# A change to a kernel

A Trainium2 kernel in raw Bass. Each change is traced through the code before it is run; then its result is given, and at the end why.

## The inputs

From the reference program:

~~~python
kernel_name = 'mk_gps_d1_gnn_r8_d0a8af'
~~~

The reference program's inputs, by name, type and shape:

~~~text
x: float32 [6250, 256]
src: int32 [100000]
dst: int32 [100000]
edge_attr_18: float32 [100000, 18]
L0_gnn_Wqkv: float32 [256, 512]
L0_gnn_bqkv: float32 [512]
L0_gnn_Wk_rpe: float32 [18, 128]
L0_gnn_bk_rpe: float32 [128]
L0_gnn_Wq_rpe: float32 [18, 128]
L0_gnn_bq_rpe: float32 [128]
L0_mix_Wqkv: float32 [768, 256]
L0_mix_bqkv: float32 [768]
L0_mix_Wproj: float32 [256, 256]
L0_mix_bproj: float32 [256]
L0_mix_temperature: float32 [1, 8, 1, 1]
L0_ffn_Wr: float32 [256, 8]
L0_ffn_br: float32 [8]
L0_ffn_W1: float32 [8, 256, 256]
L0_ffn_b1: float32 [8, 256]
L0_ffn_g1: float32 [8, 256]
L0_ffn_be1: float32 [8, 256]
L0_ffn_m1: float32 [8, 256]
L0_ffn_v1: float32 [8, 256]
L0_ffn_W2: float32 [8, 256, 256]
L0_ffn_b2: float32 [8, 256]
L0_ffn_g2: float32 [8, 256]
L0_ffn_be2: float32 [8, 256]
L0_ffn_m2: float32 [8, 256]
L0_ffn_v2: float32 [8, 256]
L0_ffn_Wo: float32 [8, 256, 256]
L0_ffn_bo: float32 [8, 256]
~~~

## The kernel

This version passes the check below. Parts that the changes do not touch are left out, as marked.

~~~python
from contextlib import ExitStack
import numpy as np
import concourse.bass as bass
from concourse import mybir
F32 = mybir.dt.float32
BF16 = mybir.dt.bfloat16
I32 = mybir.dt.int32
F32R = mybir.dt.float32r
ALU = mybir.AluOpType
ACT = mybir.ActivationFunctionType
AX = mybir.AxisListType.X
ENG = mybir.EngineType
P = 128
N, D = 6250, 256
NB = 49
# ... lines 16 to 20 left out
CH = 8
STEPS = 104
SLOTS = CH * STEPS * P
REC = 32
# ... lines 25 to 31 left out
NE = 8
CB = 7
NEG = -1.0e38
MSCALE = float(MD) ** 0.25
C_ID, C_IOTA, C_BEFORE, C_AFTER = 0, 128, 256, 384
C_SEL = 512
C_P = C_SEL + 7 * 128
C_MASK = C_P + 1
C_TILE = C_MASK + NB
C_END = C_TILE + CH * STEPS
def constants():
# ... lines 43 to 50 left out
    for part in range(3):
        for dd in range(4):
            sel[part * MD + i, 0, dd * MD + i] = 1
            for j in range(4):
                sel[part * MD + (i + 4 * j + dd) % MD, 1 + j, dd * MD + i] = 1
        sel[part * MD + i, 5, i] = 1
        sel[part * MD + (i + 16) % MD, 6, i] = 1
        sel[part * MD + i, 6, MD + i] = 1
    sel[96, 5, MD:2 * MD + 1] = 1
    sel[96, 6, 2 * MD] = 1
    c[:, C_P] = r
# ... lines 62 to 69 left out
    def f32(self, *shape, dt=None):
        n = int(np.prod(shape))
        assert self.at + n <= self.end, (self.at, n, self.end)
        ap = self.arena[:, self.at:self.at + n]
        self.at += n
        if dt is not None:
            ap = ap.bitcast(dt)
        return split(ap, shape)
# ... lines 78 to 115 left out
def at_start(b, n):
    return isinstance(b, int) and b < n
def need(eng, sem, value):
    if isinstance(value, int) and value <= 0:
        return
    eng.wait_ge(sem, value)
# ... lines 122 to 125 left out
def one_hot_rows(k, dve, low, high, n):
    col = lambda row: k.cols[:, row, bass.ds(n * 8, 8)].rearrange("p (j o) -> p j o", o=1)
    dve.tensor_tensor(high, over(k.iota_b[:, 0:NB], (0, 8), (1, NB)), col(3).to_broadcast([P, 8, NB]), ALU.is_equal)
    return dve.tensor_tensor(low, over(k.iota_b, (0, 8), (1, P)), col(2).to_broadcast([P, 8, P]), ALU.is_equal)
def phase_setup(nc, k):
    w = Space(k.arena, k.WORK0, k.BIG2)
    lin, scol_i, tcol_i, half = (w.f32(ET, dt=I32) for _ in range(4))
    bias = w.f32(k.bias3.shape[1])
    rest, part2, part3 = w.f32(k.bias3.shape[1]), w.bf16(k.bias3.shape[1]), w.bf16(k.bias3.shape[1])
    kept = Space(k.arena, k.BIG2, k.MT0)
    slin, llin, k.blank = kept.f32(ET), kept.bf16(ET), kept.f32(BLANK, REC)
    with ExitStack() as ctx:
        s = sems(nc, k, "setup", "loaded low_row ints blanked stored consts bias parts moved")
# ... lines 139 to 142 left out
        def _(sp):
# ... lines 144 to 146 left out
            sp.dma_start(bias[0:1, 0:1280], k.node_bias).then_inc(s["bias"], 16)
            sp.dma_start(bias[0:1, 1280:], k.proj_bias).then_inc(s["bias"], 16)
            sp.dma_start(k.cst, k.consts).then_inc(s["consts"], 16)
# ... lines 150 to 154 left out
            sp.dma_start(k.row_lo.rearrange("(p c) -> p c", p=P), llin).then_inc(k.rows_stored, 16)
            sp.wait_ge(s["moved"], 32)
        @block.scalar
        def _(act):
            act.wait_ge(s["consts"], 16)
            act.copy(k.ident_b, k.cst[:, C_ID:C_ID + P])
            act.copy(k.iota_b, k.cst[:, C_IOTA:C_IOTA + P])
            act.copy(k.sel_b, split(k.cst[:, C_SEL:C_SEL + 7 * P], (7, P)))
        @block.vector
        def _(dve):
# ... lines 165 to 168 left out
            dve.wait_ge(s["bias"], 32)
            dve.tensor_copy(k.bias3[0:1, :], bias[0:1, :]).then_inc(s["parts"], 1)
            dve.wait_ge(s["parts"], 1)
            dve.tensor_tensor(rest[0:1, :], bias[0:1, :], k.bias3[0:1, :], ALU.subtract).then_inc(s["parts"], 1)
# ... lines 173 to 191 left out
def phase_nodes(nc, k):
# ... lines 193 to 204 left out
    with ExitStack() as ctx:
        s = sems(nc, k, "nodes", "passed weights set x_in0 x_in1 stats mean var root_v inv xn xT_ps xT proj gnn mixed "
                 "squared qpart v1 norm2 root_n clip recip factor normed split qT_ps qT "
# ... lines 208 to 213 left out
        def _(sp):
# ... lines 215 to 217 left out
            def default_records(first):
                sp.dma_start(k.records[bass.ds(first, BLANK * P), :].rearrange("(p r) f -> p r f", p=P),
# ... lines 220 to 245 left out
        def _(pe):
# ... lines 247 to 253 left out
            def project(b, u):
                pe.wait_ge(s["xT"], b + 1)
                need(pe, s["mixed"], 3 * b)
                for bank, wt, c0, n, at in ((1, wg, 0, 512, 0), (2, wm, 0, 512, 512), (3, wm, 512, 256, 1024)):
                    for c in range(2):
                        pe.matmul(ps[:, bank, 0:n], xT[:, u, c, :], wt[:, c, c0:c0 + n],
                                  start=(c == 0), stop=False)
                    mm = pe.matmul(ps[:, bank, 0:n], k.ones_b[0:3, :], k.bias3[0:3, at:at + n],
                                   start=False, stop=True)
                mm.then_inc(s["proj"], 1)
# ... lines 264 to 272 left out
            for b, u in blocks(pe):
# ... lines 274 to 278 left out
                if not at_start(b, 1):
                    histogram(b - 1, 1 - u)
                    project(b - 1, 1 - u)
                if not at_start(b, 2):
                    queries_T(b - 2, u)
            histogram(NB - 1, 0)
            project(NB - 1, 0)
# ... lines 286 to 288 left out
        def _(act):
# ... lines 290 to 296 left out
            def keep(b, u):
                act.wait_ge(s["proj"], b + 1)
# ... lines 299 to 302 left out
                act.activation(mix[:, u, 0:8], split(ps[:, 2, 0:D], (8, MD)), ACT.Copy,
                               scale=MSCALE).then_inc(s["mixed"], 1)
# ... lines 305 to 312 left out
            for b, u in blocks(act):
                act.wait_ge(s["xT_ps"], b + 1)
                need(act, s["proj"], b - 1)
# ... lines 316 to 318 left out
                if not at_start(b, 2):
                    root_of_norms(b - 2, u)
                if not at_start(b, 1):
                    keep(b - 1, 1 - u)
                if not at_start(b, 2):
# ... lines 324 to 329 left out
        def _(dve):
# ... lines 331 to 342 left out
            def layer_norm(b, u):
# ... lines 344 to 347 left out
                dve.tensor_scalar(xn[:, u, :], xb[:, u, :], stat[:, u, 6:7], stat[:, u, 10:11],
                                  ALU.subtract, ALU.mult).then_inc(s["xn"], 1)
            def attention_inputs(b, u):
                first = at_start(b, 2)
                q = k.qtab[:, bass.ds(b, 1)].rearrange("p o t d -> p (o t) d")
                dve.wait_ge(s["gnn"], b + 1)
                dve.tensor_scalar(qs[:, u, :], gnn[:, u, 0:P], GD ** -0.5, None, ALU.mult).then_inc(s["qpart"], 1)
                dve.wait_ge(s["mixed"], 3 * b + 3)
                if not first:
                    dve.wait_ge(w_out[u], 8 * (b - u))
                mask = k.cst[:, bass.ds(C_MASK + b, 1)]
                dve.tensor_scalar(v1[:, u, :, 1:33], mix[:, u, 16:24], mask, None, ALU.mult).then_inc(s["v1"], 1)
                dve.tensor_scalar(v1[:, u, :, 0:1], split(ones[:, 0:MH], (MH, 1)), mask, None,
                                  ALU.mult).then_inc(s["v1"], 1)
# ... lines 362 to 372 left out
                dve.reciprocal(nrm[:, u, 3], nrm[:, u, 2]).then_inc(s["recip"], 1)
                dve.wait_ge(s["qpart"], 5 * b + 4)
                dve.tensor_tensor(q[:, 2], rest[:, u, :], q[:, 1], ALU.subtract).then_inc(s["qpart"], 1)
                dve.wait_ge(s["recip"], b + 1)
                dve.scalar_tensor_tensor(nrm[:, u, 4], nrm[:, u, 3], MSCALE, factor, ALU.mult,
                                         ALU.mult).then_inc(s["factor"], 1)
                dve.wait_ge(s["factor"], b + 1)
                if not first:
                    dve.wait_ge(e_out[u], 8 * (b - u))
                fac = nrm[:, u, 4]
                dve.tensor_tensor(qn[:, u], mix[:, u, 0:8], over(fac, (1, 8), (0, MD)),
                                  ALU.mult).then_inc(s["normed"], 1)
                fk = nrm[:, u, 4, 8:16]
                dve.tensor_tensor(kext[:, u, :, 0:32], mix[:, u, 8:16], over(fk, (1, 8), (0, 32)),
                                  ALU.mult).then_inc(s["normed"], 1)
                dve.tensor_tensor(kext[:, u, :, 32:48], mix[:, u, 8:16, 0:16], over(fk, (1, 8), (0, 16)),
                                  ALU.mult).then_inc(s["normed"], 1)
# ... lines 390 to 406 left out
            for b, u in blocks(dve):
# ... lines 408 to 412 left out
                if not at_start(b, 2):
# ... lines 414 to 418 left out
def phase_kv_sums(nc, k):
# ... lines 420 to 425 left out
    with ExitStack() as ctx:
        s = sems(nc, k, "kv", "set in0 in1 pairs lin used summed copied turned")
# ... lines 428 to 438 left out
        def _(dve):
# ... lines 440 to 443 left out
            for b, u in blocks(dve):
                dve.wait_ge(arrived[u], 16 * (b - u) + 32)
                for half in (0, 1):
                    need(dve, s["used"], 2 * b + half - 1)
                    a = kext[:, u, 4 * half:4 * half + 4]
                    dve.tensor_tensor(over(kk[:, half], (PAIRS, 4), (MD, ND), (1, MD)),
                                      over(a, (48, 4), (0, ND), (1, MD)),
                                      over(a, (48, 4), (1, ND), (1, MD)), ALU.mult).then_inc(s["pairs"], 1)
        @block.tensor
        def _(pe):
# ... lines 454 to 459 left out
            for b, u in blocks(pe):
                for half in (0, 1):
                    pe.wait_ge(s["pairs"], 2 * b + half + 1)
                    pe.wait_ge(s["lin"], 2 * b + half + 1)
                    for j in range(4):
                        h = 4 * half + j
                        hp, side = h // 2, 64 * (h % 2)
                        pe.matmul(ps[side:side + 33, hp, :], v1[:, u, h, :], kk[:, half, j, 0:512],
                                  start=False, stop=False, skip_group_check=True)
                        mm = pe.matmul(ps[side:side + 33, 4, 65 * hp:65 * hp + 65], v1[:, u, h, :],
# ... lines 470 to 478 left out
        def _(act):
# ... lines 480 to 482 left out
                    need(act, s["used"], 2 * b + half - 1)
                    act.copy(over(kk[:, half, 0, 544:], (PAIRS, 4), (1, MD)),
                             kext[:, u, 4 * half:4 * half + 4, 0:32]).then_inc(s["lin"], 1)
            act.wait_ge(s["used"], 2 * NB)
            for side in (0, 64):
                r = slice(side, side + 33)
                for hp in range(4):
                    act.mul(sums[r, hp, 0:32], ps[r, hp, 0:32], 0.5)
                    act.copy(sums[r, hp, 32:512], ps[r, hp, 32:512])
                    act.mul(sums[r, hp, 512:544], ps[r, 4, 65 * hp:65 * hp + 32], 0.5)
                    act.mul(sums[r, hp, 544:576], ps[r, 4, 65 * hp + 32:65 * hp + 64], MSCALE ** 2)
                    last = act.mul(sums[r, hp, 576:577], ps[r, 4, 65 * hp + 64:65 * hp + 65], MSCALE ** 4)
            last.then_inc(s["copied"], 1)
            act.wait_ge(s["turned"], 1)
            for bank in range(5):
                for side in (0, 1):
                    src = split(ps[:, bank, :], (4, P))[:, :, 64 * side:64 * side + 33]
                    dst = k.mt[:, 4 * bank:4 * bank + 4, side, :]
                    act.copy(dst[:, :, 32 * side:32 * side + 32], src[:, :, 1:33])
                    act.copy(dst[:, :, 64 + 32 * side:96 + 32 * side], src[:, :, 0:1].to_broadcast([P, 4, 32]))
def phase_starts(nc, k):
    w = Space(k.arena, k.WORK0, k.COLS0)
    ones, one_b = w.f32(P), w.bf16(P)
    tot, count, tiles, ends, first = w.f32(NB), w.f32(NB, dt=I32), w.f32(NB), w.f32(NB), w.f32(NB)
    whole = w.f32(NB, dt=I32)
    end_col, after = w.f32(2), w.bf16(CH * STEPS)
    half = CH * STEPS // 2
    ps = k.ps
    with ExitStack() as ctx:
        s = sems(nc, k, "starts", "set sums turned col after blocks d")
        block = ctx.enter_context(nc.Block())
        @block.tensor
        def _(pe):
            pe.wait_ge(s["set"], 1)
            pe.matmul(ps[:, 1, 0:NB], ones, k.start, start=True, stop=True)
            pe.matmul(ps[:, 2, 0:NB], k.cst[:, C_AFTER:C_AFTER + P], k.start, start=True,
                      stop=True).then_inc(s["sums"], 1)
            pe.wait_ge(s["d"], 5)
            pe.transpose(ps[0:NB, 3, 0:P], ends, k.ident).then_inc(s["turned"], 1)
            pe.wait_ge(s["after"], 1)
            for c in range(2):
                mm = pe.matmul(ps[0:1, 4 + c, 0:half], one_b[0:NB, 0:1], after[0:NB, c * half:(c + 1) * half],
                               start=True, stop=True)
            mm.then_inc(s["blocks"], 1)
        @block.vector
        def _(dve):
            done = 0
            def then(ins):
                nonlocal done
                done += 1
                ins.then_inc(s["d"], 1)
                dve.wait_ge(s["d"], done)
            dve.memset(one_b, 1.0)
            dve.memset(ones, 1.0).then_inc(s["set"], 1)
            dve.wait_ge(s["sums"], 1)
            then(dve.tensor_scalar(tot, ps[:, 1, 0:NB], float(P - 1), None, ALU.add))
            then(dve.tensor_copy(count, tot))
            then(dve.tensor_scalar(whole, count, 7, None, ALU.arith_shift_right))
            then(dve.tensor_copy(tiles, whole))
            then(dve.tensor_tensor_scan(ends, ones[:, 0:NB], tiles, 0.0, ALU.mult, ALU.add))
            then(dve.tensor_tensor(first, ends, tiles, ALU.subtract))
            then(dve.scalar_tensor_tensor(k.start, first, float(P), ps[:, 2, 0:NB], ALU.mult, ALU.add))
            dve.wait_ge(s["turned"], 1)
            dve.tensor_copy(end_col[0:NB, 0:1], ps[0:NB, 3, 0:1]).then_inc(s["col"], 1)
            dve.wait_ge(s["col"], 1)
            dve.tensor_scalar(after[0:NB, :], k.cst[0:NB, C_TILE:C_END], end_col[0:NB, 0:1], None,
                              ALU.is_ge).then_inc(s["after"], 1)
            dve.wait_ge(s["blocks"], 1)
            for c in range(2):
                dve.tensor_scalar(k.blocks[0:1, c * half:(c + 1) * half], ps[0:1, 4 + c, 0:half], float(NB - 1),
                                  None, ALU.min)
def phase_mix_scatter(nc, k):
    w = Space(k.arena, k.WORK0, k.MT0)
    wp = w.f32(4, D)
    qT = w.bf16(2, 4, P)
    a_sb = w.f32(2, 2, 4 * P)
    qq = w.f32(2, 5, 4 * P)
    xb, y, yT, xo, rn = w.f32(2, D), w.f32(4, P), w.f32(4, P), w.f32(2, D), w.f32(4, P)
    row_s, row_lo = w.f32(2, 8 * P), w.bf16(2, 8 * P)
    low_T, low, high = w.f32(2, 8, P), w.bf16(2, 8, P), w.bf16(2, 8, NB)
# ... lines 563 to 569 stand in the diff
        s = sems(nc, k, "mix", "weights q_in0 q_in1 x_in0 x_in1 a_ps a4_ps b_ps a_sb a4_sb qq y y_sb recip yT "
# ... lines 571 to 577 stand in the diff
        block = ctx.enter_context(nc.Block())
        @block.sync
        def _(sp):
            sp.dma_start(wp[0:64], k.proj_w).then_inc(s["weights"], 16)
            sp.wait_ge(e["set"], 1)
            sp.wait_ge(k.rows_stored, 32)
            for b, u in blocks(sp):
# ... lines 585 to 590 stand in the diff
                                 ).then_inc(rows[half], 16)
                    need(sp, stored[2 * u + half], 64 * (b - u))
                    sp.dma_start(rec[:, 2 * u + half, :, 0:R_ONE], k.attr[:, bass.ds(n * 8, 8), :]
                                 ).then_inc(attr[2 * u + half], 16)
                    need(sp, s["qq"], 5 * n - 5)
                    sp.dma_start(qT[0:97, half],
                                 k.qT_rows[bass.ds(b * 97, 97), 512 * half:512 * half + 512].rearrange(
                                     "p (h n) -> p h n", h=4)).then_inc(q_in[half], 16)
                need(sp, s["xo"], b - 1)
# ... lines 600 to 605 stand in the diff
            pool.wait_ge(k.blanks_stored, 16 * (SLOTS // (BLANK * P)))
            for b, u in blocks(pool):
                for half in (0, 1):
                    v = 2 * u + half
                    pool.wait_ge(attr[v], 8 * (b - u) + 16)
                    pool.wait_ge(e["fields"], 2 * b + half + 1)
                    pool.wait_ge(e["slots"], 2 * b + half + 1)
                    pool.sem_inc(e["passed"])
                    for j in range(8):
# ... lines 615 to 622 stand in the diff
                n = (NB + 1 - u) // 2
                pool.wait_ge(out[u], 16 * n)
                pool.wait_ge(stored[2 * u], 128 * n)
                pool.wait_ge(stored[2 * u + 1], 128 * n)
        @block.tensor
        def _(pe):
            def sum_head(b, half, j):
                n = 2 * b + half
                if j == 0:
                    pe.wait_ge(s["qq"], 5 * n + 5)
                    if half == 0:
                        need(pe, s["y_sb"], b)
                hp, side = (4 * half + j) // 2, j % 2
                for g in range(5):
                    r = slice(0, P) if g < 4 else slice(0, 65)
                    mm = pe.matmul(ps[:, 4, hp * P:(hp + 1) * P], k.mt[r, 5 * hp + g, side, :],
                                   qq[r, half, g, j * P:(j + 1) * P], start=(g == 0 and side == 0),
                                   stop=(g == 4 and side == 1))
# ... lines 641 to 647 stand in the diff
                pe.matmul(ps[:, 5, 0:D], k.ones_b[0:3, :], k.bias3[0:3, 1280:], start=False,
                          stop=True).then_inc(s["proj"], 1)
            def count(n, u, part):
                for j in range(8):
                    c0, m = (j + 1, 7 - j) if part == 0 else (0, j + 1)
                    if m:
                        mm = pe.matmul(ps[:, 6, c0 * NB:(c0 + m) * NB], low[:, u, j, :],
                                       over(high[:, u, j, :], (0, m), (1, NB)), start=False, stop=False,
                                       skip_group_check=True)
                return mm
            def count_own(n, u):
                pe.wait_ge(e["hot"], n + 1)
                count(n, u, 0).then_inc(e["count"], 1)
# ... lines 661 to 666 stand in the diff
                                   start=True, stop=True)
                mm.then_inc(e["looked"], 1)
            pe.matmul(ps[:, 6, 0:8 * NB], k.ident, over(k.start, (0, 8), (1, NB)), start=True, stop=False,
                      skip_group_check=True)
            def first_factors(b, half):
                n = 2 * b + half
                q = qT[0:97, half].rearrange("p h n -> p (h n)")
                pe.wait_ge(q_in[half], 16 * (b + 1))
                need(pe, s["a_sb"], n)
                pe.matmul(ps[:, 0, :], k.sel_b[0:97, 0, :], q, start=True, stop=True).then_inc(s["a_ps"], 1)
                need(pe, s["a4_sb"], n)
                pe.matmul(ps[0:65, 1, :], k.sel_b[0:97, 5, 0:65], q, start=True,
                          stop=True).then_inc(s["a4_ps"], 1)
            pe.wait_ge(s["weights"], 16)
            first_factors(0, 0)
            for b, _ in blocks(pe):
                first = at_start(b, 1)
                for half in (0, 1):
                    n = 2 * b + half
                    q = qT[0:97, half].rearrange("p h n -> p (h n)")
                    for g in range(5):
                        m = 5 * half + g
                        need(pe, s["qq"], 10 * b + m - 1)
                        if g < 4:
                            pe.matmul(ps[:, 2 + m % 2, :], k.sel_b[0:97, 1 + g, :], q, start=True,
                                      stop=True).then_inc(s["b_ps"], 1)
                        else:
                            pe.matmul(ps[0:65, 2 + m % 2, :], k.sel_b[0:97, 6, 0:65], q, start=True,
                                      stop=True).then_inc(s["b_ps"], 1)
                        if g >= 1:
                            if half == 1:
                                sum_head(b, 0, g - 1)
                            elif not first:
                                sum_head(b - 1, 1, g - 1)
                        if g in (0, 2) and not (first and n == 0):
# ... lines 702 to 714 stand in the diff
                act.wait_ge(e["count"], n + 1)
                need(act, e["looked"], n - 1)
                act.copy(table[:, u], split(ps[:, 6, 0:8 * NB], (8, NB))).then_inc(e["table"], 1)
            def first_factors(n, half):
                act.wait_ge(s["a_ps"], n + 1)
                need(act, s["qq"], 5 * n - 5)
                act.copy(a_sb[:, half, 0], ps[:, 0, :]).then_inc(s["a_sb"], 1)
                act.wait_ge(s["a4_ps"], n + 1)
# ... lines 723 to 730 stand in the diff
                for half in (0, 1):
                    n = 2 * b + half
                    if not at_start(n, 1):
                        tables(n - 1, 1 - half)
                    if not (isinstance(b, int) and n == LAST):
# ... lines 736 to 741 stand in the diff
                             k.cols[:, 0:3, bass.ds(n * 8, 8)]).then_inc(e["fields"], 1)
            keep_sums(NB - 1)
            tables(LAST, 1)
        @block.vector
        def _(dve):
            def divide(b, part):
# ... lines 748 to 758 stand in the diff
                if not at_start(b, 2):
                    dve.wait_ge(out[u], 8 * (b - u))
                dve.tensor_tensor(xo[:, u, :], ps[:, 5, 0:D], xb[:, u, :], ALU.add).then_inc(s["xo"], 1)
            def one_hot(b, u, part):
# ... lines 763 to 772 stand in the diff
                    for j in range(4 * part - 8, 4 * part - 4):
                        last = dve.scalar_tensor_tensor(junk_e[:, j, :], row_s[:, u, j * P:(j + 1) * P],
                                                        k.cols[:, 1, bass.ds(n * 8 + j, 1)],
                                                        k.cst[:, C_BEFORE:C_BEFORE + P], ALU.is_equal, ALU.mult,
                                                        accum_out=before[:, u, j:j + 1])
                if part == 3:
                    last.then_inc(e["ranks"], 1)
            def slots(n, u, v, b):
                dve.wait_ge(e["looked"], n + 1)
                dve.tensor_tensor(junk_g, split(ps[:, 7, 0:8 * NB], (8, NB)), high[:, u], ALU.mult
                                  ).then_inc(e["summed"], 1)
                dve.wait_ge(e["summed"], n + 1)
                dve.tensor_reduce(rank[:, u, :], junk_g, AX, ALU.add).then_inc(e["ranked"], 1)
# ... lines 786 to 791 stand in the diff
            for b, u in blocks(dve):
                start = at_start(b, 1)
                for half in (0, 1):
                    n = 2 * b + half
                    dve.wait_ge(s["a_sb"], n + 1)
                    dve.wait_ge(s["a4_sb"], n + 1)
                    need(dve, s["y"], n - 1)
                    for g in range(5):
                        m = 5 * half + g
                        r = slice(0, P) if g < 4 else slice(0, 65)
                        dve.wait_ge(s["b_ps"], 10 * b + m + 1)
                        dve.tensor_tensor(qq[r, half, g], ps[r, 2 + m % 2, :], a_sb[r, half, int(g == 4)],
# ... lines 804 to 810 stand in the diff
                        elif half == 1:
                            slots(n - 1, 0, 2 * u, b)
                        elif not start:
                            slots(n - 1, 1, 3 - 2 * u, b - 1)
            add(NB - 2, 1)
            divide(NB - 1, 0)
            divide(NB - 1, 1)
            slots(LAST, 1, 1, NB - 1)
            add(NB - 1, 0)
def records_of(k, g):
    return k.records.rearrange("(c g e) f -> g e c f", c=CH, g=STEPS)[bass.ds(g, 1)].rearrange(
        "o e c f -> (o e) c f")
def blocks_of(nc, k, g, engine):
    return nc.values_load_multi_w_load_instructions(
        k.blocks[0:1, bass.ds(g * CH, CH)], engines=[engine], min_val=0, max_val=NB - 1,
        skip_runtime_bounds_check_because="phase_starts keeps them at most NB - 1")[1]
def phase_compat(nc, k):
    w = Space(k.arena, k.WORK0, k.BIG1)
    rec, kg = w.f32(4, CH, REC), w.f32(4, CH, P)
    t_int = w.f32(4, CH, dt=I32)
    hot, hot_T = w.bf16(2, CH, P), w.bf16(2, CH, P)
    rec_T = w.f32(2, 2, P)
    ks, prod = w.f32(2, 4, P), w.f32(2, 4, P)
    score, node = w.f32(4, CH, GH), w.f32(4, CH, GH)
    wr = w.f32(4, 2 * P)
    ps = k.ps
    with ExitStack() as ctx:
        s = sems(nc, k, "compat", "passed weights r_in0 r_in1 r_in2 r_in3 t k_in0 k_in1 k_in2 k_in3 hot hot_ps hot_T "
                 "rec_ps rec_T qk ks prod score node turned stored")
        r_in = (s["r_in0"], s["r_in1"], s["r_in2"], s["r_in3"])
        k_in = (s["k_in0"], s["k_in1"], s["k_in2"], s["k_in3"])
        block = ctx.enter_context(nc.Block())
        @block.sync
        def _(sp):
            sp.dma_start(wr, k.rpe_w).then_inc(s["weights"], 16)
            for g, v in fours(sp, STEPS):
                need(sp, s["rec_ps"], g - 3)
                need(sp, s["hot"], g - 3)
                need(sp, s["node"], g - 3)
                sp.dma_start(rec[:, v], records_of(k, g)).then_inc(r_in[v], 16)
        @block.gpsimd
        def _(pool):
            for g, v in fours(pool, STEPS):
                pool.wait_ge(s["t"], g + 1)
                need(pool, s["ks"], 2 * g - 6)
                pool.sem_inc(s["passed"])
                for c in range(CH):
                    pool.indirect_dma_start(out=kg[:, v, c, :], out_offset=None, in_=k.k_rows,
                                            in_offset=bass.IndirectOffsetOnAxis(ap=t_int[:, v, c:c + 1], axis=0)
                                            ).then_inc(k_in[v], 16)
        @block.tensor
        def _(pe):
            def products(g, v):
                u = v % 2
                blk = blocks_of(nc, k, g, ENG.PE)
                pe.wait_ge(s["rec_T"], g + 1)
                pe.wait_ge(s["hot_T"], g + 1)
                for half in (0, 1):
                    need(pe, s["prod"], 2 * g + half - 1)
                    for j in range(4):
                        c = 4 * half + j
                        bank, at = 2 + 2 * half + j // 2, (j % 2) * 2 * P
                        pe.matmul(ps[:, bank, at:at + 2 * P], rec_T[:, u, half, :], wr[:, j, :], start=True,
                                  stop=False, skip_group_check=True)
                        for part in range(3):
                            q = k.qtab[:, bass.ds(blk[c], 1), part, :].rearrange("p o d -> p (o d)")
                            mm = pe.matmul(ps[:, bank, at:at + P], hot_T[:, u, c, :], q, start=False,
                                           stop=(part == 2), skip_group_check=True)
                    mm.then_inc(s["qk"], 1)
            def turn(g, v):
                pe.wait_ge(s["score"], 2 * g + 2)
                pe.wait_ge(s["node"], g + 1)
                need(pe, s["stored"], g)
                pe.transpose(ps[:, 6, 0:P], score[:, v].rearrange("p c h -> p (c h)"), k.ident)
                pe.transpose(ps[:, 6, P:2 * P], node[:, v].rearrange("p c h -> p (c h)"),
                             k.ident).then_inc(s["turned"], 1)
            pe.wait_ge(s["weights"], 16)
            for g, v in fours(pe, STEPS):
                pe.wait_ge(r_in[v], 4 * (g - v) + 16)
                need(pe, s["rec_T"], g)
                for half in (0, 1):
                    mm = pe.transpose(ps[:, 1, half * P:(half + 1) * P],
                                      rec[:, v, 4 * half:4 * half + 4].rearrange("p c f -> p (c f)"), k.ident)
# ... lines 894 to 899 left out
                if not at_start(g, 1):
                    products(g - 1, (v - 1) % 4)
                if not at_start(g, 3):
# ... lines 903 to 907 left out
        def _(act):
# ... lines 909 to 912 left out
            for g, v in fours(act, STEPS):
# ... lines 914 to 920 left out
                act.copy(node[:, v], over(rec[:, v, 0, R_S:], (REC, CH), (0, GH))).then_inc(s["node"], 1)
                if not at_start(g, 3):
# ... lines 923 to 926 left out
        def _(dve):
            def scores(g, v):
                dve.wait_ge(k_in[v], 32 * (g - v) + 128)
                for half in (0, 1):
# ... lines 931 to 940 left out
                    dve.tensor_tensor(product, qk[:, :, :, 0:P], sum_, ALU.mult).then_inc(s["prod"], 1)
# ... lines 942 to 947 left out
            for g, v in fours(dve, STEPS):
                dve.wait_ge(r_in[v], 4 * (g - v) + 16)
                need(dve, k_in[v], 32 * (g - v))
                dve.tensor_copy(t_int[:, v, :], over(rec[:, v, 0, R_T:], (REC, CH))).then_inc(s["t"], 1)
                need(dve, s["hot_ps"], g - 1)
                for c in range(CH):
                    last = dve.tensor_scalar(hot[:, v % 2, c, :], k.iota_b, rec[:, v, c, R_LO:R_LO + 1], None,
                                             ALU.is_equal)
                last.then_inc(s["hot"], 1)
                if not at_start(g, 2):
# ... lines 958 to 960 left out
def phase_seg_max(nc, k):
# ... lines 962 to 966 left out
    with ExitStack() as ctx:
# ... lines 968 to 981 left out
        def _(dve):
# ... lines 983 to 991 left out
            then(dve.tensor_scalar(breaks[:, 1:L], breaks[:, 1:L], NEG, None, ALU.mult))
# ... lines 993 to 1001 left out
            first, last, fwd, bwd = (row[0:1, n] for n in range(4))
            from_left, from_right, apart, many, both = (carry[0:1, n] for n in range(5))
            then(dve.memset(carry[0:1], NEG))
            dve.tensor_tensor(apart[:, 1:CH], first[:, 1:CH], last[:, 0:CH - 1], ALU.not_equal)
            then(dve.tensor_tensor(many, first, last, ALU.not_equal))
            dve.tensor_scalar(apart[:, 1:CH], apart[:, 1:CH], NEG, None, ALU.mult)
            then(dve.tensor_scalar(many, many, NEG, None, ALU.mult))
            for c in range(1, CH):
                then(dve.tensor_tensor(both[:, c], from_left[:, c - 1], many[:, c - 1], ALU.add))
                then(dve.tensor_tensor(both[:, c], both[:, c], fwd[:, c - 1], ALU.max))
                then(dve.tensor_tensor(from_left[:, c], both[:, c], apart[:, c], ALU.add))
            for c in range(CH - 2, -1, -1):
                then(dve.tensor_tensor(both[:, c], from_right[:, c + 1], many[:, c + 1], ALU.add))
                then(dve.tensor_tensor(both[:, c], both[:, c], bwd[:, c + 1], ALU.max))
                then(dve.tensor_tensor(from_right[:, c], both[:, c], apart[:, c + 1], ALU.add))
# ... lines 1017 to 1023 left out
def phase_messages(nc, k):
    w = Space(k.arena, 0, k.BIG1)
    rec, vg = w.f32(4, CH, REC), w.f32(4, CH, D)
# ... lines 1027 to 1029 left out
    with ExitStack() as ctx:
# ... lines 1031 to 1036 left out
        def _(sp):
            for g, v in fours(sp, STEPS):
                need(sp, s["hot"], g - 3)
                sp.dma_start(rec[:, v], records_of(k, g)).then_inc(r_in[v], 16)
# ... lines 1041 to 1051 left out
        def _(act):
# ... lines 1053 to 1056 left out
            for g, v in fours(act, STEPS):
                need(act, s["ex_ps"], g - 1)
                act.activation(ex[:, v % 2, :], k.scores[:, bass.ds(g * P, P)], ACT.Exp).then_inc(s["ex"], 1)
                if not at_start(g, 1):
# ... lines 1061 to 1063 left out
        def _(pe):
# ... lines 1065 to 1072 left out
            for g, v in fours(pe, STEPS):
# ... lines 1074 to 1076 left out
                if not at_start(g, 2):
# ... lines 1078 to 1081 left out
        def _(dve):
# ... lines 1083 to 1088 left out
            def messages(g, v, c):
# ... lines 1090 to 1092 left out
                dve.tensor_tensor(split(msg[:, v % 2, c, 0:D], (GH, 16)), split(vg[:, v, c], (GH, 16)),
                                  over(msg[:, v % 2, c, D:], (1, GH), (0, 16)), ALU.mult).then_inc(s["msg"], 1)
            def both(g, v):
                blk = None if at_start(g, 1) else blocks_of(nc, k, g - 1, ENG.DVE)
# ... lines 1097 to 1103 left out
            for g, v in fours(dve, STEPS):
                dve.wait_ge(r_in[v], 4 * (g - v) + 16)
                need(dve, v_in[v], 32 * (g - v))
                dve.tensor_copy(t_int[:, v, :], over(rec[:, v, 0, R_T:], (REC, CH))).then_inc(s["t"], 1)
                dve.tensor_tensor(hot[:, v], over(k.iota_b, (0, CH), (1, P)), over(rec[:, v, 0, R_LO:], (REC, CH), (0, P)),
                                  ALU.is_equal).then_inc(s["hot"], 1)
                if not at_start(g, 2):
# ... lines 1111 to 1113 left out
def phase_norm2(nc, k):
    w = Space(k.arena, k.WORK0, k.BIG2)
    wr, bias, ones = w.f32(2, NE), w.f32(NE), w.f32(P)
# ... lines 1117 to 1119 left out
    with ExitStack() as ctx:
# ... lines 1121 to 1125 left out
        def _(sp):
            sp.dma_start(wr, k.route_w).then_inc(s["weights"], 16)
            sp.dma_start(bias[0:1, :], k.route_bias).then_inc(s["weights"], 16)
# ... lines 1129 to 1143 left out
        def _(pe):
            def logits(b, u):
# ... lines 1146 to 1149 left out
                pe.matmul(ps[0:NE, 1 + u, 0:P], bias[0:1, :], ones[0:1, :], start=False,
# ... lines 1151 to 1153 left out
            for b, u in blocks(pe):
# ... lines 1155 to 1159 left out
                if not at_start(b, 1):
# ... lines 1161 to 1163 left out
        def _(act):
# ... lines 1165 to 1171 left out
            for b, u in blocks(act):
# ... lines 1173 to 1178 left out
                if not at_start(b, 1):
# ... lines 1180 to 1182 left out
        def _(dve):
            def residual(b, u):
# ... lines 1185 to 1189 left out
                dve.tensor_tensor(split(g1[:, u, :], (GH, 16)), split(acc[:, 0:D], (GH, 16)),
                                  over(inv_den[:, u, :], (1, GH), (0, 16)), ALU.mult).then_inc(s["g1"], 1)
# ... lines 1192 to 1204 left out
            for b, u in blocks(dve):
# ... lines 1206 to 1211 left out
                dve.tensor_scalar(xn[:, u, :], x1[:, u, :], stat[:, u, 6:7], stat[:, u, 10:11],
                                  ALU.subtract, ALU.mult).then_inc(s["xn"], 1)
def phase_route(nc, k):
# ... lines 1215 to 1219 left out
    with ExitStack() as ctx:
# ... lines 1221 to 1255 left out
        def _(dve):
# ... lines 1257 to 1269 left out
            then(dve.tensor_tensor(k.gate, low, over(sinv, (1, NB), (0, NE)), ALU.mult))
# ... lines 1271 to 1275 left out
            for layer in (0, 1):
                bias, gain, shift, mean, _var = (k.bn_sb[:, 5 * layer + n, :] for n in range(5))
                then(dve.reciprocal(v[4], v[2 * layer]))
                then(dve.tensor_tensor(k.scale[:, layer, :], gain, v[4], ALU.mult))
                then(dve.tensor_tensor(v[5], bias, mean, ALU.subtract))
                then(dve.tensor_tensor(v[6], v[5], k.scale[:, layer, :], ALU.mult))
                then(dve.tensor_tensor(k.shift[:, layer, :], v[6], shift, ALU.add))
def phase_experts(nc, k):
# ... lines 1284 to 1290 left out
    with ExitStack() as ctx:
# ... lines 1292 to 1300 left out
        def _(sp):
# ... lines 1302 to 1305 left out
            for r in rounds(sp, ROUNDS):
# ... lines 1307 to 1314 left out
                if at_start(r, 1):
# ... lines 1316 to 1324 left out
        def _(pe):
            def three_passes(out, hi, lo, moving_hi, moving_lo):
                passes = [(hi, moving_hi), (hi, moving_lo), (lo, moving_hi)]
# ... lines 1328 to 1332 left out
            def hidden(r, e, layer):
                for ot in (0, 1):
                    m = 4 * e + 2 * layer + ot
                    need(pe, s["h"], 4 * NE * r + m - 1)
                    for half in (0, 1):
                        n = slice(half * HALF, (half + 1) * HALF)
                        unit = slice(ot * P, (ot + 1) * P)
                        hi, lo = (x_hi, x_lo) if layer == 0 else (h_hi[:, 0], h_lo[:, 0])
                        mm = three_passes(ps[:, 2 * (m % 2) + half, 0:HALF],
                                          lambda c: w_hi[:, layer, e, c, unit], lambda c: w_lo[:, layer, e, c, unit],
                                          lambda c: hi[:, c, n], lambda c: lo[:, c, n])
# ... lines 1344 to 1362 left out
            for r in rounds(pe, ROUNDS):
                first = isinstance(r, int)
                pe.wait_ge(s["x_lo"], r + 1)
                for e in range(NE):
                    if first:
# ... lines 1368 to 1371 left out
                    elif not first:
# ... lines 1373 to 1379 left out
        def _(act):
            for r in rounds(act, ROUNDS):
                for e in range(NE):
                    for layer in (0, 1):
                        for ot in (0, 1):
# ... lines 1385 to 1387 left out
                            act.activation(split(h[:, m % 2], (2, HALF)),
                                           ps[:, 2 * (m % 2):2 * (m % 2) + 2, 0:HALF], ACT.Relu,
                                           bias=k.shift[:, layer, 2 * e + ot:2 * e + ot + 1],
                                           scale=k.scale[:, layer, 2 * e + ot:2 * e + ot + 1]).then_inc(s["h"], 1)
        @block.vector
        def _(dve):
# ... lines 1394 to 1415 left out
            def add(r, e):
                for nb in range(CB):
# ... lines 1418 to 1421 left out
                    dve.scalar_tensor_tensor(y[:, nb, :], ps[:, 4 + (CB * e + nb) % 4, 0:D], gate, y[:, nb, :],
                                             ALU.mult, ALU.add).then_inc(s["y"], 1)
# ... lines 1424 to 1433 left out
            for r in inner_rounds(dve, ROUNDS):
                first = isinstance(r, int)
                for e in range(NE):
                    if at_start(r, 1) and e + 1 < NE:
                        weights(e + 1)
                    parts(r, e, 0)
                    if e == NE - 1 and not (first and r == ROUNDS - 1):
# ... lines 1441 to 1443 left out
                    elif not at_start(r, 1):
# ... lines 1445 to 1453 left out
def build(nc, x, src_lin, src_col, dst_col, attr, consts, gnn_w, mix_w, node_bias, temperature, proj_w, proj_bias,
# ... lines 1455 to 1462 left out
    k.row_s, k.row_lo = scratch("row_s", [EP]), scratch("row_lo", [EP], BF16)
    k.records = scratch("records", [SLOTS, REC])
# ... lines 1465 to 1469 left out
    with ExitStack() as ctx:
# ... lines 1471 to 1476 left out
        k.cst = c.f32(C_END + C_END % 2)[:, 0:C_END]
# ... lines 1478 to 1481 left out
        k.gate, k.scale, k.shift, k.bn_sb = c.f32(NB, NE), c.f32(2, 16), c.f32(2, 16), c.f32(10, 16)
        k.ident = k.cst[:, C_ID:C_ID + P]
# ... lines 1484 to 1514 left out
def layout(inputs):
# ... lines 1516 to 1526 left out
    one = np.concatenate([np.concatenate([a["L0_gnn_Wq_rpe"], a["L0_gnn_Wk_rpe"]], 1),
                          np.concatenate([row(a["L0_gnn_bq_rpe"]), row(a["L0_gnn_bk_rpe"])], 1),
                          np.zeros((REC - 19, 2 * P), f)])
    rpe = np.zeros((4, REC, 4, 2 * P), f)
# ... lines 1531 to 1560 left out
~~~

## The check

Each version is built for the chip and then run in the instruction-level simulator with its race detector on. The run must end, and the outputs must be finite and agree with the reference within bounds. A version can fail by a data race, a semaphore race, a deadlock, NaN or inf, wrong values, a read of memory that it has not written, or a refusal by the build. The simulator fills memory that was never written with NaN and refuses most reads of bytes that still belong to an earlier tile.

## Change 1, to the kernel above

~~~diff
--- before.py
+++ after.py
@@ -563,7 +563,7 @@
     table = w.f32(2, 8, NB)
     junk_e, junk_g = w.f32(8, P), w.f32(8, NB)
     before, rank, slot = w.f32(2, 8), w.f32(2, 8), w.f32(4, 8, dt=I32)
-    rec = w.f32(4, 8, REC)
+    rec, minus_p = w.f32(4, 8, REC), w.f32(2)[:, 0:1]
     ps = k.ps
     LAST = 2 * NB - 1
     with ExitStack() as ctx:
@@ -571,7 +571,7 @@
                  "proj xo out0 out1")
         q_in, x_in, out = (s["q_in0"], s["q_in1"]), (s["x_in0"], s["x_in1"]), (s["out0"], s["out1"])
         e = sems(nc, k, "edges", "passed set rows0 rows1 attr0 attr1 attr2 attr3 hot high fields count table looked "
-                 "summed ranked ranks slots stored0 stored1 stored2 stored3")
+                 "summed ranked ranks slots apart low_T stored0 stored1 stored2 stored3")
         rows = (e["rows0"], e["rows1"])
         attr = (e["attr0"], e["attr1"], e["attr2"], e["attr3"])
         stored = (e["stored0"], e["stored1"], e["stored2"], e["stored3"])
@@ -585,6 +585,7 @@
                 for half in (0, 1):
                     n = 2 * b + half
                     need(sp, e["ranks"], n - 1)
+                    need(sp, e["low_T"], n - 1)
                     sp.dma_start(row_s[:, half, :], k.row_s[bass.ds(n * 8 * P, 8 * P)].partition_broadcast(P)
                                  ).then_inc(rows[half], 16)
                     sp.dma_start(row_lo[:, half, :], k.row_lo[bass.ds(n * 8 * P, 8 * P)].partition_broadcast(P)
@@ -600,6 +601,10 @@
                 sp.dma_start(xb[:, u, :], k.x[bass.ds(b * P, P), :]).then_inc(x_in[u], 16)
         @block.gpsimd
         def _(pool):
+            def normalise(b):
+                pool.wait_ge(s["recip"], 2 * b + 2)
+                need(pool, s["proj"], b)
+                pool.tensor_tensor(yT[0:64], y[0:64], rn[0:64], ALU.mult).then_inc(s["yT"], 1)
             def store(b, u):
                 pool.wait_ge(s["xo"], b + 1)
                 pool.dma_start(k.xm_rows[bass.ds(b * P, P), :], xo[:, u, :]).then_inc(out[u], 16)
@@ -615,8 +620,11 @@
                         pool.indirect_dma_start(out=k.records, out_offset=bass.IndirectOffsetOnAxis(
                             ap=slot[:, v, j:j + 1], axis=0), in_=rec[:, v, j, :], in_offset=None
                         ).then_inc(stored[v], 16)
+                if not at_start(b, 1):
+                    normalise(b - 1)
                 if not at_start(b, 2):
                     store(b - 2, u)
+            normalise(NB - 1)
             store(NB - 2, 1)
             store(NB - 1, 0)
             for u in (0, 1):
@@ -641,7 +649,7 @@
                 if j == 3:
                     mm.then_inc(s["y"], 1)
             def project(b):
-                pe.wait_ge(s["yT"], 2 * b + 2)
+                pe.wait_ge(s["yT"], b + 1)
                 need(pe, s["xo"], b)
                 for hp in range(4):
                     pe.matmul(ps[:, 5, 0:D], yT[0:64, hp, :], wp[0:64, hp, :], start=(hp == 0), stop=False)
@@ -661,6 +669,7 @@
             def look_up(n, u):
                 pe.wait_ge(e["table"], n + 1)
                 count(n, u, 1)
+                pe.wait_ge(e["low_T"], n + 1)
                 need(pe, e["summed"], n)
                 for j in range(8):
                     mm = pe.matmul(ps[:, 7, j * NB:(j + 1) * NB], low_T[:, u, j, :], table[:, u, j, :],
@@ -702,13 +711,14 @@
                             (count_own, look_up)[g // 2](n - 1, 1 - half)
                         if g == 3 and not (isinstance(b, int) and n == LAST):
                             first_factors(b + half, 1 - half)
-                        if half == 1 and not first and g == 4:
-                            project(b - 1)
+                        if half == 0 and g == 1 and not at_start(b, 2):
+                            project(b - 2)
             for j in range(4):
                 sum_head(NB - 1, 1, j)
             count_own(LAST, 1)
+            project(NB - 2)
+            look_up(LAST, 1)
             project(NB - 1)
-            look_up(LAST, 1)
         @block.scalar
         def _(act):
             def tables(n, u):
@@ -723,8 +733,16 @@
                 act.copy(a_sb[0:65, half, 1], ps[0:65, 1, :]).then_inc(s["a4_sb"], 1)
             def keep_sums(b):
                 act.wait_ge(s["y"], 2 * b + 2)
-                need(act, s["yT"], 2 * b)
+                need(act, s["yT"], b)
                 act.copy(y, split(ps[:, 4, :], (4, P))).then_inc(s["y_sb"], 1)
+            def columns(b, u):
+                n = 2 * b + u
+                act.wait_ge(rows[u], 32 * (b + 1))
+                need(act, e["looked"], n - 1)
+                lo = low_T[:, u].rearrange("p j e -> p (j e)")
+                act.activation(lo, row_lo[:, u, :], ACT.Abs, bias=minus_p).then_inc(e["apart"], 1)
+                act.wait_ge(e["apart"], n + 1)
+                act.activation(lo, lo, ACT.Relu, bias=1.0, scale=-1.0).then_inc(e["low_T"], 1)
             act.wait_ge(e["set"], 1)
             first_factors(0, 0)
             for b, u in blocks(act):
@@ -736,6 +754,7 @@
                         first_factors(n + 1, 1 - half)
                     if half == 0 and not at_start(b, 1):
                         keep_sums(b - 1)
+                    columns(b, half)
                     v = 2 * u + half
                     need(act, stored[v], 64 * (b - u))
                     act.copy(rec[:, v, :, R_T:R_LO + 1].rearrange("p e f -> p f e"),
@@ -748,11 +767,8 @@
                 hp = slice(2 * part, 2 * part + 2)
                 if part == 0:
                     dve.wait_ge(s["y_sb"], b + 1)
+                    need(dve, s["yT"], b)
                 dve.reciprocal(rn[0:64, hp], y[64:128, hp]).then_inc(s["recip"], 1)
-                dve.wait_ge(s["recip"], 2 * b + part + 1)
-                if part == 0:
-                    need(dve, s["proj"], b)
-                dve.tensor_tensor(yT[0:64, hp], y[0:64, hp], rn[0:64, hp], ALU.mult).then_inc(s["yT"], 1)
             def add(b, u):
                 dve.wait_ge(s["proj"], b + 1)
                 dve.wait_ge(x_in[u], 8 * (b - u) + 16)
@@ -763,10 +779,8 @@
                 n = 2 * b + u
                 if part == 0:
                     dve.wait_ge(rows[u], 32 * (b + 1))
+                if part == 1:
                     need(dve, e["looked"], n - 1)
-                    dve.tensor_scalar(low_T[:, u].rearrange("p j e -> p (j e)"), row_lo[:, u, :],
-                                      k.cst[:, C_P:C_P + 1], None, ALU.is_equal)
-                if part == 1:
                     need(dve, e["slots"], n - 1)
                     one_hot_rows(k, dve, low[:, u], high[:, u], n).then_inc(e["hot"], 1)
                 if part >= 2:
@@ -786,6 +800,7 @@
                 dve.wait_ge(e["ranked"], n + 1)
                 need(dve, stored[v], 64 * (b - v // 2))
                 dve.tensor_tensor(slot[:, v, :], before[:, u, :], rank[:, u, :], ALU.add).then_inc(e["slots"], 1)
+            dve.tensor_scalar(minus_p, k.cst[:, C_P:C_P + 1], -1.0, None, ALU.mult)
             dve.memset(rec, 0.0).then_inc(e["high"], 1)
             dve.wait_ge(e["high"], 1)
             dve.memset(rec[:, :, :, R_ONE:R_ONE + 1], 1.0).then_inc(e["set"], 1)
@@ -804,7 +819,7 @@
                                           ALU.mult).then_inc(s["qq"], 1)
                         if g in (1, 2) and half == 1 and not start:
                             divide(b - 1, g - 1)
-                        if g == 1 and half == 0 and not at_start(b, 2):
+                        if g == 3 and half == 0 and not at_start(b, 2):
                             add(b - 2, u)
                         if g < 4:
                             one_hot(b, half, g)
~~~

### Trace

1. The hunks, in order.
- Allocation: `minus_p`, one f32 column out of two per partition.
- Semaphores: `apart` and `low_T` join the `edges` set.
- sync: one more wait, `need(sp, e["low_T"], n - 1)`, before the `row_s`/`row_lo` loads.
- gpsimd: `normalise(b)` (waits `recip`, `proj`; writes `yT`; increments `yT`), called after both scatter halves of block b as `normalise(b - 1)`, and once after the loop.
- tensor: `project(b)` waits `yT` at b + 1; `look_up` also waits `low_T`; `project(b - 2)` moves to half 0, g == 1; the tail is reordered.
- scalar: `keep_sums` waits `yT` at b; `columns` builds `low_T` with Abs and then Relu.
- vector: `divide` keeps only the reciprocal; `one_hot` loses the `low_T` write and its `looked` wait goes to part 1; `minus_p` is written at the start; `add` moves from g == 1 to g == 3.

2. `minus_p`: who writes it before the first read? `dve.tensor_scalar(minus_p, ...)` stands before `dve.memset(rec, 0.0).then_inc(e["high"], 1)`, then comes a wait on `high`, then the second memset increments `set`. The scalar engine does `act.wait_ge(e["set"], 1)` before its loop. The Trainium skill (PSUM page) calls the VectorE queue strict FIFO, and the `high` wait stands between the two. Space grows by 8 bytes per partition. Closed.

3. `columns` values and operands. For partition p, `Abs(row_lo - p)` gives 0 on a match and at least 1 for another integer; `Relu(1 - that)` gives 1 or 0, the same as `is_equal`. The bias is a [P,1] column in SBUF, then the immediate 1.0; the Trainium skill (ScalarE page) allows both forms, and lists relu and abs among the fillers of every table set. The second activation rewrites `lo` in place only after `act.wait_ge(e["apart"], n + 1)`, and `apart` rises by one per n. Closed.

4. `low_T` and `row_lo` reuse. At n = 2 the scalar engine writes slot 0 again, after `need(act, e["looked"], 1)`, so `look_up(0)` has finished. The tensor engine reads slot u after `low_T` reaches n + 1. The load of `row_lo` for n = 2 waits for `low_T` at 1, which is the completed Relu of n = 0, later than the Abs that reads `row_lo`. `row_s` remains guarded by `ranks`. Closed.

5. `one_hot` without the wait in part 0. Part 0 now only waits `rows`. The writes of `low` and `high` happen in part 1, which takes `need(dve, e["looked"], n - 1)` and the `slots` wait first. At n = 2 that is `looked` 1, the reads of slot 0 by `look_up(0)`. Closed.

6. `y`, `rn`, `yT` hazards. `normalise(b)` reads `y[0:64]` and `rn[0:64]` after `recip` 2b + 2; the vector engine passed `y_sb` before those reciprocals, so `y` is written. `keep_sums(b)` rewrites `y` after `yT` reaches b, that is, after `normalise(b - 1)`. `divide(b, 0)` has `need(dve, s["yT"], b)` before it rewrites `rn`. `yT` is rewritten after `proj` b, so `project(b - 1)` has read it. All operands lie in SBUF, which GpSimd may read. No hazard here.

7. Progress of the new chain. The question is whether `normalise(b)` on the pool queue can be reached before the tensor engine needs it. Pool, block 1: for half 0 it waits `e["slots"]` at 2·1 + 0 + 1 = 3, for half 1 at 2·1 + 1 + 1 = 4, issues the scatters, and only then comes to `normalise(b - 1)` = `normalise(0)`. In block 0 the call is skipped by `not at_start(b, 1)`. So the first increment of `yT` needs `slots` = 4.

8. Who brings `slots` to 4? The only increment is at the end of `slots(n, ...)`, one per call, so the fourth comes from `slots(3)`. The vector loop calls it in the g == 4 arm: `elif not start: slots(n - 1, 1, 3 - 2 * u, b - 1)`, with half = 0 and n - 1 = 3, so n = 4, block 2, half 0, g = 4. Its first line is `dve.wait_ge(e["looked"], n + 1)`, which is `looked` >= 4.

9. Who brings `looked` to 4? `look_up(3)`, since `mm.then_inc(e["looked"], 1)` fires once per call. The tensor engine calls `(count_own, look_up)[g // 2](n - 1, 1 - half)` for g in (0, 2). For n - 1 = 3 this is n = 4, block 2, half 0, g = 2.

10. What stands ahead of that on the tensor queue? In block 2, half 0:
- g = 0: the `b_ps` matmul and `count_own(3)`.
- g = 1: the `b_ps` matmul, `sum_head(1, 1, 0)`, then `if half == 0 and g == 1 and not at_start(b, 2): project(b - 2)`, which is `project(0)`.

`project(0)` starts with `pe.wait_ge(s["yT"], b + 1)`, that is `yT` >= 1. The wait holds the engine's stream, so g = 2 with `look_up(3)` is never reached before it.

11. The cycle, closed with numbers. PE (block 2, g = 1) waits `yT` >= 1. `yT` comes from pool `normalise(0)`, behind `slots` >= 4. `slots` 4 comes from the vector engine's `slots(3)` at block 2, g = 4, behind `looked` >= 4. `looked` 4 comes from PE's `look_up(3)` at block 2, g = 2, behind the wait in `project(0)`. A second edge says the same: the vector engine reaches g = 4 only past `dve.wait_ge(s["b_ps"], 10 * b + m + 1)` for m = 2, 3 and 4, and PE issues those three matmuls after g = 1.

12. Could the block indices be off by one so that the ring opens? If the pool reached `normalise(0)` in block 0, `slots` 2 would do, and `slots(1)` runs in vector block 1. But the call is `normalise(b - 1)` under `not at_start(b, 1)` and stands at the level of `for half`, after both halves. No other line increments `yT`; the vector engine's increment was removed. The definition of `blocks` is left out, but the waits are written in b itself, so peeled or looped trips give the same values. The ring stands on every schedule.

13. Did the old placement have this ring? There `yT` was produced by the vector engine in `divide`, at half 1, g = 1 and 2, independent of the scatters' `slots` wait, and `project(b - 1)` stood at half 1, g = 4. The dependence on the pool's scatter of the following block is new.

14. Remaining places. `add(b - 2, u)` at g == 3 waits `proj` b - 1 from PE's g = 1; in itself it is consistent, but it also stands behind the stuck `project(0)`. The tail order `project(NB - 2)`, `look_up(LAST, 1)`, `project(NB - 1)` has the same shape: `normalise(NB - 2)` follows the pool's wait for `slots(LAST)`, which needs `look_up(LAST)`, placed after `project(NB - 2)`. It would also lock, but block 2 comes first.

15. Weighing. The data accesses checked are ordered, and the operands are legal as far as the printed lines show. The ring of PE, pool and vector engine at block 2 is certain and involves no timing. The forecast is that the tensor engine stops in `project(0)`, the other engines stop behind it, and the run does not end.

Verdict before the run: it deadlocks (chance of passing: 3 in 100).

### Result

The version deadlocked.

~~~text
DeadlockException: Deadlock detected!
simulate(): machine quiescent with 6 timeline(s) still parked — deadlock:
  Core 0: PL waits for DVE, DVE waits for PE, PE waits for PL.
  The program has branches, so an instruction said to be still to come may never run.
  Core 0: PL is stuck at I-1929 (EventSemaphore, just before kernel.py:620): edges_slots (Sem203) is 3 and must be >= 4. DVE I-3482 (TensorTensor, kernel.py:802) would add 1, but comes 28 instructions after I-3397, where DVE is stuck; 6 more instructions would add to it.
  Core 0: DVE is stuck at I-3397 (TensorTensor, kernel.py:818): mix_b_ps (Sem174) is 22 and must be >= 23. PE I-2420 (Matmult, kernel.py:700) adds 1 on each pass of its loop, and PE is stuck in that loop at I-2451; 29 more instructions would add to it.
  Core 0: PE is stuck at I-2451 (RegisterAlu, just before kernel.py:655): mix_yT (Sem181) is 0 and must be >= 1. PL I-1955 (TensorTensor, kernel.py:607) would add 1, but comes 18 instructions after I-1929, where PL is stuck; 4 more instructions would add to it.
  Core 0: ACT is stuck at I-13138 (FusedRegOps, just before kernel.py:731): mix_a_ps (Sem172) is 5 and must be >= 6. PE I-2505 (Matmult, kernel.py:685) would add 1, but comes 39 instructions after I-2451, where PE is stuck; 4 more instructions would add to it.
  Core 0: SP is stuck at I-13111 (FusedRegOps, just before kernel.py:601): mix_xo (Sem183) is 0 and must be >= 1. DVE I-3441 (TensorTensor, kernel.py:777) would add 1, but comes 14 instructions after I-3397, where DVE is stuck; 4 more instructions would add to it.
~~~

## Trying a fix

Steps 7 to 11 found it: PL lacks edges_slots 4, DVE mix_b_ps 23, PE mix_yT 1. With the other engines' code left as it is, a repair must free normalise(b - 1) from block b's slots waits; placed before the scatters, it needs only recip 2b, which the vector engine gives before slots 2b + 1.

~~~diff
--- before.py
+++ after.py
@@ -611,4 +611,6 @@
             pool.wait_ge(k.blanks_stored, 16 * (SLOTS // (BLANK * P)))
             for b, u in blocks(pool):
+                if not at_start(b, 1):
+                    normalise(b - 1)
                 for half in (0, 1):
                     v = 2 * u + half
@@ -621,6 +623,4 @@
                             ap=slot[:, v, j:j + 1], axis=0), in_=rec[:, v, j, :], in_offset=None
                         ).then_inc(stored[v], 16)
-                if not at_start(b, 1):
-                    normalise(b - 1)
                 if not at_start(b, 2):
                     store(b - 2, u)
~~~

In block 1 normalise(0) now waits only recip 2, so project(0) gets yT 1 before look_up(3). In the tail, normalise(NB - 2) precedes the last scatters, while normalise(NB - 1) may follow them because look_up(LAST) precedes project(NB - 1). Counts and space are unchanged. The remaining risk is a race or wrong value in columns that the deadlock hid; the printed waits order those accesses, so a pass is expected. Chance of passing: 88 in 100.

The patched version passed the check.

The run confirms that the printed ring is gone, tail included; the patched version was not run on a chip. The patch cures the fault and keeps `normalise` on the pool. Two phrases are too strong. Besides `recip`, `need(pool, s["proj"], b)` asks for `proj` b - 1. Half 0's wait, `slots` 2b + 1, closes no ring; between the halves would also do. Block b's first scatters now stand behind the multiply.

## Why change 1 failed

The rule comes from the code: each engine's stream runs its waits in order, so an increment placed behind a wait cannot satisfy what that wait needs. Before the change, the vector engine raised `yT` in `divide` on its own queue, and the increments for block b - 1 did not stand behind the pool's wait for `slots` 2b + 2.

A chip would hang too: the Trainium skill's hang page lists an unsatisfiable set of semaphore waits as a cause (not run).

The trace in hindsight. Steps 7 to 11 decided it. Step 11's second edge, through `b_ps`, is where the vector engine actually stopped. Step 12 rested on the left-out definition of `blocks`; the result bears it out. In step 13, "independent" is too wide: the vector engine already waited for scatters of earlier blocks through `stored`; the dependence on the following block's scatters is new. The second lock of step 14, in the tail, was never reached. By the printed lines the patched version does not have it: `normalise(NB - 2)` there precedes the wait for `slots(LAST)`. The pass also found no fault in the accesses of steps 2 to 6, in the simulator only.

To carry over. When work moves to another engine's queue, list the waits that now stand ahead of its increment there, and follow each to its producer to see whether that producer sits, directly or through other engines, behind a wait for that increment, be that wait new or old.
